# A change to a kernel

A Trainium2 kernel in Tile for eight cores. Each change is traced through the code before it is run; then its result is given, and at the end why.

## The inputs

From the reference program:

~~~python
kernel_name = 'mk_vit_tower_cls_d1_tok_img1024_r4_1e375f'
~~~

The reference program's inputs, by name, type and shape, before any split over the cores:

~~~text
x: bfloat16 [8, 512, 256, 4]
cls_tok: bfloat16 [1, 1, 256]
L0_tok_weight: bfloat16 [256, 4]
L0_tok_weighted_sum: bfloat16 [256, 256]
L0_attn_w_qkv: bfloat16 [768, 256]
L0_attn_b_qkv: bfloat16 [768]
L0_attn_w_out: bfloat16 [256, 256]
L0_attn_b_out: bfloat16 [256]
L0_ffn_W_router: bfloat16 [256, 8]
L0_ffn_W_gate: bfloat16 [8, 256, 512]
L0_ffn_b_gate: bfloat16 [8, 512]
L0_ffn_W_up: bfloat16 [8, 256, 512]
L0_ffn_b_up: bfloat16 [8, 512]
L0_ffn_W_out: bfloat16 [8, 512, 256]
L0_ffn_b_out: bfloat16 [8, 256]
~~~

## The kernel

This version passes the check below. Parts that the changes do not touch are left out, as marked.

~~~python
import numpy as np
import ml_dtypes
import concourse.bass as bass
from concourse import mybir
from concourse.libnrt import PhysicalAddress, logical_to_physical_core_id
from concourse.replica_groups import get_dma_mask_from_physical
BF = mybir.dt.bfloat16
F16 = mybir.dt.float16
U16 = mybir.dt.uint16
F32 = mybir.dt.float32
U32 = mybir.dt.uint32
I32 = mybir.dt.int32
ACT = mybir.ActivationFunctionType
OP = mybir.AluOpType
AX = mybir.AxisListType
NTOK = 513
NP = 528
NQ = 544
NG = 65
TT = 88
E = 8
HALVES = [(0, 257), (257, 271)]
NEWTON = 2
PIECES = [(0, 2), (2, 2), (4, 1), (5, 1)]
SENDS = [(0, 1), (1, 1), (2, 1), (4, 1), (3, 1), (5, 1)]
def input_shard_spec():
    return {"x": (("core_a", "core_b", "hbm"), None, None, None)}
def _consts():
    q = np.arange(128)
    ident = np.eye(128)
    blk = (q[:, None] // 16 == np.arange(8)[None, :]).astype(np.float64)
    iota8 = np.tile(np.arange(8)[None, :], (128, 1))
    d16 = (q[:, None] % 16 == np.arange(16)[None, :]).astype(np.float64)
    tri = (q[:, None] < q[None, :]).astype(np.float64)
    i128 = np.tile(q[None, :], (128, 1))
    i16 = np.tile(np.arange(16)[None, :], (128, 1))
    ct = np.tile((np.arange(8)[:, None] - np.arange(8)[None, :] + 6).reshape(1, 64), (128, 1))
    dec = np.tile(np.array([[0] + [-1] * 8]), (128, 1))
    return np.concatenate([ident, blk, iota8, d16, tri, i128, i16, ct, dec, q[:, None]], 1).astype(ml_dtypes.bfloat16)
def _consts16():
    q = np.arange(128)
    rep2 = 2.0 * (q[:, None] % 16 == q[None, :] % 16)
    itok = np.tile(1 + np.arange(NP)[None, :], (128, 1))
    tok = 1 + q[:, None] + TT * np.arange(6)[None, :]
    return np.concatenate([rep2, itok, tok], 1).astype(np.float16)
def kernel(tc, ins, outs):
    nc = tc.nc
    out = outs[0]
    pe, dve, act, pool = nc.tensor, nc.vector, nc.scalar, nc.gpsimd
    cnp = _consts()
    cdram = nc.inline_tensor(cnp, name="consts_tbl")
    cnp16 = _consts16()
    cdram16 = nc.inline_tensor(cnp16, name="consts16_tbl")
    with (
        tc.tile_pool(name="sb", bufs=1) as sb,
        tc.tile_pool(name="wk", bufs=2) as wk,
        tc.tile_pool(name="ps", bufs=4, space=bass.MemoryType.PSUM) as ps,
    ):
        def pst(name, tag="m"):
            return ps.tile([128, 512], F32, name=name, tag=tag, bufs=4 if tag == "m" else 2)
        def psb(name, tag="m"):
            return ps.tile([128, 1024], BF, name=name, tag=tag, bufs=4 if tag == "m" else 2)
        groups8 = [list(range(8))]
        mine = [sb.tile([TT, nt, 256], BF, name=f"mine{i}") for i, (t0, nt) in enumerate(SENDS)]
        with tc.manual_schedule():
            _compute(tc, nc, ins, cnp, cdram, cnp16, cdram16, sb, wk, pst, psb, mine)
        e01 = sb.tile([TT, 2, 8, 256], BF, name="every01", tag="u2")
        every = [e01[:, 0], e01[:, 1]] + [sb.tile([TT, 8, 256], BF, name=f"every{i + 2}", tag=t)[:] for i, t in enumerate(("u3", "eC", "hc", "kd"))]
# ... lines 69 to 90 left out
def _compute(tc, nc, ins, cnp, cdram, cnp16, cdram16, sb, wk, pst, psb, mine):
    pe, dve, act, pool = nc.tensor, nc.vector, nc.scalar, nc.gpsimd
    if True:
        xs = sb.tile([128, 4, 1024], BF, name="xs", tag="u2")
        xin = ins["x"].rearrange("a (t p) i d -> p (a t) (i d)", p=128)
        cst = sb.tile([128, cnp.shape[1]], BF, name="cst")
        ws = sb.tile([128, 2, 256], BF, name="ws")
        wd = sb.tile([128, 2, 4], BF, name="wd")
# ... lines 99 to 101 left out
        for t in range(2):
            pool.dma_start(out=xs[:, t, :], in_=xin[:, t, :])
        for t in range(2, 4):
            nc.sync.dma_start(out=xs[:, t, :], in_=xin[:, t, :])
# ... lines 106 to 115 left out
        clsr = sb.tile([1, 256], BF, name="clsr")
        nc.sync.dma_start(out=clsr[:], in_=ins["cls_tok"].rearrange("a b c -> (a b) c"))
        wqkv = sb.tile([128, 6, 256], BF, name="wqkv", tag="wqkv")
        nc.sync.dma_start(out=wqkv[:], in_=ins["L0_attn_w_qkv"].rearrange("(k p) c -> p k c", p=128))
        wor = sb.tile([128, 2, 256], BF, name="wor")
        nc.sync.dma_start(out=wor[:], in_=ins["L0_attn_w_out"].rearrange("(k p) c -> p k c", p=128))
        bqkv = ins["L0_attn_b_qkv"]
        bq = sb.tile([8, 32], BF, name="bq")
        nc.sync.dma_start(out=bq[:], in_=bqkv[0:256].rearrange("(h c) -> h c", c=32))
        bkv = sb.tile([16, 2, 16], BF, name="bkv")
        nc.sync.dma_start(out=bkv[:], in_=bqkv[256:768].rearrange("(t h c) -> h t c", t=2, c=16))
        bo = sb.tile([1, 256], BF, name="bo")
        nc.sync.dma_start(out=bo[:], in_=ins["L0_attn_b_out"].rearrange("(a c) -> a c", a=1))
        wr = sb.tile([128, 2, 8], BF, name="wr")
        nc.sync.dma_start(out=wr[:], in_=ins["L0_ffn_W_router"].rearrange("(k p) e -> p k e", p=128))
        bgu = sb.tile([64, 128], BF, name="bgu")
        nc.sync.dma_start(out=bgu[0:32, :], in_=ins["L0_ffn_b_gate"].rearrange("e (m p) -> (e m) p", p=128))
        nc.sync.dma_start(out=bgu[32:64, :], in_=ins["L0_ffn_b_up"].rearrange("e (m p) -> (e m) p", p=128))
        bout = sb.tile([8, 256], BF, name="bout")
        nc.sync.dma_start(out=bout[:], in_=ins["L0_ffn_b_out"][:, :])
        wg = sb.tile([128, E, 2, 512], BF, name="wg")
        wu = sb.tile([128, E, 2, 512], BF, name="wu")
        wf = sb.tile([128, E, 4, 256], BF, name="wf")
        c16 = sb.tile([128, cnp16.shape[1]], F16, name="c16")
# ... lines 140 to 143 left out
        bge = sb.tile([8, 8, 128], BF, name="bge")
# ... lines 145 to 149 left out
        warm = sb.tile([128, 512], BF, name="warm")
# ... lines 151 to 154 left out
        ones = sb.tile([128, 128], BF, name="ones")
        dve.memset(ones[:], 1.0 / 256.0)
        act.preload_act_table_set("natural_log_exp_and_others")
        eps1 = sb.tile([128, 1], F32, name="eps1")
        dve.memset(eps1[:], 1e-5)
        nones = sb.tile([128, 128], BF, name="nones")
        dve.memset(nones[:], -1.0 / 256.0)
        onesb = sb.tile([TT, 128], BF, name="onesb")
        dve.memset(onesb[:], 1.0)
        onerow = sb.tile([1, 208], BF, name="onerow")
        dve.memset(onerow[:], 1.0)
        xT = sb.tile([128, 8, NP], BF, name="xT", tag="u3")
        dve.memset(xT[:, :, 0:1], 0.0)
        dve.memset(xT[:, :, NTOK:NP], 0.0)
        hn = sb.tile([128, 2, NQ], BF, name="hn")
        dve.memset(hn[:, :, NP:NQ], 0.0)
        wo = sb.tile([128, 2, 512], BF, name="wo")
        pool.memset(wo[:], 0.0)
        for k in range(2):
            for d2 in range(2):
                pool.tensor_copy(out=wo[:, k, 128:384].rearrange("p (j e) -> p j e", e=16)[:, :, d2 * 8:d2 * 8 + 8],
                                 in_=wor[:, k, :].rearrange("p (j e) -> p j e", e=16)[:, :, d2:16:2])
        hnp = sb.tile([128, 1 + NP, 2], BF, name="hnp")
        o9 = sb.tile([TT, 9], I32, name="o9")
        h1b, hlo, sq2 = [], [], []
        one32 = sb.tile([128, 1], F32, name="one32")
        for pi, (t0, nt) in enumerate(PIECES):
            cn = nt * TT
            for nm, lst in (("h1b", h1b), ("hlo", hlo), ("sqb", sq2)):
                lst.append(sb.tile([128, 2, cn + 40], BF, name=f"{nm}{pi}"))
        def pads():
            pool.memset(hnp[:, 0:1, :], 0.0)
            pool.memset(o9[:], 0)
            pool.memset(one32[:], 1.0)
            for pi, (t0, nt) in enumerate(PIECES):
                for lst in (h1b, hlo, sq2):
                    pool.memset(lst[pi][:, :, nt * TT:nt * TT + 40], 0.0)
        dg = sb.tile([128, 2, 4, 128], BF, name="dg")
        wdf = sb.tile([128, 2, 4], F32, name="wdf")
        dve.tensor_copy(out=wdf[:], in_=wd[:])
        for d in range(4):
            dve.tensor_scalar(out=dg[:, 0, d, :], in0=ident, scalar1=wdf[:, 0, d:d + 1], scalar2=None, op0=OP.mult)
            act.mul(dg[:, 1, d, :], ident, wdf[:, 1, d:d + 1])
        wemb = sb.tile([128, 2, 4, 256], BF, name="wemb", tag="wemb")
        for oc in range(2):
            for ic in range(2):
                p = pst("wembp")
                pe.matmul(p[:, :], lhsT=ws[:, oc, ic * 128:(ic + 1) * 128], rhs=dg[:, oc].rearrange("p d o -> p (d o)"), start=True, stop=True)
                eng = act.copy if ic == 0 else dve.tensor_copy
                eng(out=wemb[:, ic, :, oc * 128:(oc + 1) * 128], in_=p[:, :].rearrange("p (d o) -> p d o", d=4))
        h32 = sb.tile([128, 2, NP], F32, name="h32")
        h16 = sb.tile([128, 2, NP], BF, name="h16")
        for t in range(4):
            p = psb("xtp")
            xv = xs[:, t, :].rearrange("p (i d) -> p i d", d=4)
            for ic in range(2):
                for d in range(4):
                    k = ic * 4 + d
                    pe.transpose(p[:, k * 128:(k + 1) * 128], xv[:, ic * 128:(ic + 1) * 128, d], ident)
            eng = act.copy if t % 2 == 1 else dve.tensor_copy
            eng(out=xT[:, :, 1 + t * 128:1 + (t + 1) * 128], in_=p[:, :].rearrange("p (k n) -> p k n", k=8))
        def embed(c0, cn, oc):
            p = pst("hp")
            for k in range(8):
                pe.matmul(p[:, 0:cn], lhsT=wemb[:, k // 4, k % 4, oc * 128:(oc + 1) * 128], rhs=xT[:, k, c0:c0 + cn],
                          start=(k == 0), stop=(k == 7 and c0 > 0), skip_group_check=True)
            if c0 == 0:
                pe.matmul(p[:, 0:1], lhsT=clsr[0:1, oc * 128:(oc + 1) * 128], rhs=onerow[:, 0:1], start=False, stop=True, skip_group_check=True)
            act.copy(out=h16[:, oc, c0:c0 + cn], in_=p[:, 0:cn])
            dve.tensor_copy(out=h32[:, oc, c0:c0 + cn], in_=p[:, 0:cn])
        def ln_var(sq, nt, tag):
            var = pst("var", tag)
            for t in range(nt):
                for oc in range(2):
                    pe.matmul(var[0:TT, t:t + 1], lhsT=sq[:, oc, t * TT:(t + 1) * TT], rhs=ones[:, 0:1], start=(oc == 0), stop=(oc == 1), skip_group_check=True)
            return var
        def rstd(var, eps, *outs):
            lv_ = wk.tile([TT, 6], F32, name="lnv")
            act.activation(lv_[:], var[0:TT, 0:6], ACT.Ln, bias=eps) if eps is not None else act.activation(lv_[:], var[0:TT, 0:6], ACT.Ln)
            for o in outs:
                act.activation(o, lv_[:], ACT.Exp, scale=-0.5)
        def ln_bcast(rs, t0, nt, tag):
            rb = pst("rb", tag)
            for t in range(nt):
                for k in range(2):
                    pe.matmul(rb[:, t * TT:(t + 1) * TT], lhsT=rs[:, k, t0 + t:t0 + t + 1].to_broadcast([TT, 128]), rhs=ident[0:TT, 0:TT], start=(k == 0), stop=(k == 1), skip_group_check=True)
            return rb[:, 0:nt * TT].unsqueeze(1).to_broadcast([128, 2, nt * TT])
        hc1 = sb.tile([128, 2, NP], F32, name="hc1", tag="hc")
        sq1 = sb.tile([128, 2, NP], BF, name="sq1", tag="sq")
        def mean1(c0, cn):
            mean = pst("mean", "t")
            for oc in range(2):
                pe.matmul(mean[:, 0:cn], lhsT=ones[:], rhs=h16[:, oc, c0:c0 + cn], start=(oc == 0), stop=(oc == 1))
            return mean
        def center1(mean, c0, cn):
            dve.tensor_tensor(out=hc1[:, :, c0:c0 + cn], in0=h32[:, :, c0:c0 + cn], in1=mean[:, 0:cn].unsqueeze(1).to_broadcast([128, 2, cn]), op=OP.subtract)
        def square1(c0, cn):
            act.activation(sq1[:, :, c0:c0 + cn], hc1[:, :, c0:c0 + cn], ACT.Square)
        sets = [(s, 128 + 16 * s) for s in range(16)] + [(16 + s, 16 * s - 128) for s in range(9, 16)]
        wsh = sb.tile([128, 23, 256], BF, name="wsh", tag="wsh")
        wpos = {sid: j for j, (sid, _) in enumerate(sets)}
        def windows(a, eng, tag="t"):
            grp = sets[a:a + 4]
            n = len(grp)
            p = psb("wop", tag)
            for j, (sid, off) in enumerate(grp):
                for oc in range(2):
                    pe.transpose(p[:, j * 256 + oc * 128:j * 256 + (oc + 1) * 128], wo[:, oc, off:off + 128], ident)
            if eng is None:
                return lambda e: e(out=wsh[:, a:a + n, :], in_=p[:, 0:n * 256].rearrange("p (s c) -> p s c", s=n))
            eng(out=wsh[:, a:a + n, :], in_=p[:, 0:n * 256].rearrange("p (s c) -> p s c", s=n))
        embed(*HALVES[0], 0)
# ... lines 267 to 271 left out
        square1(*HALVES[0])
        windows(20, act.copy, "acc")
        mb = mean1(*HALVES[1])
        center1(mb, *HALVES[1])
        square1(*HALVES[1])
        wrh = sb.tile([128, 2, 8], BF, name="wrh")
        wrl = sb.tile([128, 2, 8], BF, name="wrl")
        wrf = sb.tile([128, 2, 8], F32, name="wrf")
        def router_weights():
            p = pst("wrm", "t")
            for kc in range(2):
                pe.matmul(p[:, 0:8], lhsT=nones[:], rhs=wr[:, kc, :], start=(kc == 0), stop=(kc == 1), skip_group_check=True)
            dve.tensor_tensor(out=wrf[:], in0=p[:, 0:8].unsqueeze(1).to_broadcast([128, 2, 8]), in1=wr[:], op=OP.add)
            dve.tensor_copy(out=wrh[:], in_=wrf[:])
            dve.tensor_tensor(out=wrl[:], in0=wrf[:], in1=wrh[:], op=OP.subtract)
        wqT = sb.tile([128, 2, 256], BF, name="wqT")
        wkT = sb.tile([128, 2, 16, 2, 16], BF, name="wkT")
        wvT = sb.tile([128, 2, 16, 16], BF, name="wvT")
        wtp = []
        for kc in range(2):
# ... lines 292 to 295 left out
            if kc == 0:
                windows(0, dve.tensor_copy, "acc")
                windows(4, dve.tensor_copy, "m")
        tokf = sb.tile([TT, 6], F32, name="tokf")
        dve.tensor_copy(out=tokf[:], in_=tokv[0:TT, :])
        iopf = sb.tile([128, 1], F32, name="iopf")
        dve.tensor_copy(out=iopf[:], in_=iop)
        epsr = sb.tile([1, 12], BF, name="epsr")
        ehi = float(ml_dtypes.bfloat16(1e-5))
        dve.memset(epsr[:, 0:6], ehi)
        dve.memset(epsr[:, 6:12], 1e-5 - ehi)
        lvp = psb("lvp", "acc")
        pe.transpose(lvp[0:16, 0:16], bkv[:, 1, :], ident[0:16, 0:16])
        var1 = ln_var(sq1, 6, "acc")
        for kc, p in enumerate(wtp):
            act.copy(out=wqT[:, kc, :], in_=p[:, 0:256])
            for dup in range(2):
                act.copy(out=wkT[:, kc, :, dup, :], in_=p[:, 256:512].rearrange("c (g d) -> c g d", d=16))
            if kc == 0:
                rs1 = wk.tile([TT, 2, 6], BF, name="lnrs")
                y1 = wk.tile([TT, 6], F32, name="lny1")
                rstd(var1, eps1[0:TT, :], rs1[:, 0, :], y1[:])
                dve.tensor_tensor(out=rs1[:, 1, :], in0=y1[:], in1=rs1[:, 0, :], op=OP.subtract)
            act.copy(out=wvT[:, kc].rearrange("c d g -> c g d"), in_=p[:, 512:768].rearrange("c (g d) -> c g d", d=16))
        windows(8, act.copy, "m")
        rbb = [ln_bcast(rs1, t0, 3, "m") for t0 in (0, 3)]
        blkf = sb.tile([128, 8], F32, name="blkf")
        dve.tensor_copy(out=blkf[:], in_=blk)
        lq = sb.tile([8, 4, 32], BF, name="lq")
        dve.tensor_copy(out=lq[:], in_=bq[:].unsqueeze(1).to_broadcast([8, 4, 32]))
        lk = sb.tile([16, 8, 16], BF, name="lk")
        dve.tensor_copy(out=lk[:], in_=bkv[:, 0, :].unsqueeze(1).to_broadcast([16, 8, 16]))
        lvt = sb.tile([16, 16], BF, name="lvt")
        dve.tensor_copy(out=lvt[:], in_=lvp[0:16, 0:16])
        par16 = sb.tile([16, 2], F32, name="par16")
        dve.tensor_reduce(out=par16[:], in_=d16[0:16, :].rearrange("p (a t) -> p t a", t=2), axis=AX.X, op=OP.add)
        lv = sb.tile([16, 4, 2, 16], BF, name="lv")
        for d2 in range(2):
            dve.tensor_scalar(out=lv[:, :, d2, :], in0=lvt[:].unsqueeze(1).to_broadcast([16, 4, 16]), scalar1=par16[:, d2:d2 + 1], scalar2=None, op0=OP.mult)
            pair = sb.tile([16, 8], BF, name="pair")
        dve.tensor_tensor(out=pair[:], in0=d16[0:16, 0:16:2], in1=d16[0:16, 1:16:2], op=OP.add)
        for r, c0 in zip(rbb, (0, 3 * TT)):
            cn = 3 * TT
            dve.tensor_tensor(out=hn[:, :, c0:c0 + cn], in0=hc1[:, :, c0:c0 + cn], in1=r, op=OP.mult)
        bT = sb.tile([128, 32], F32, name="bT")
        p = pst("btp", "acc")
        pe.matmul(p[:, 0:8], lhsT=lq[:].rearrange("k a b -> k (a b)"), rhs=ident[0:8, 0:8], start=True, stop=True, skip_group_check=True)
        pe.matmul(p[:, 8:24], lhsT=lk[:].rearrange("k a b -> k (a b)"), rhs=ident[0:16, 0:16], start=True, stop=True, skip_group_check=True)
        pe.matmul(p[:, 24:32], lhsT=lv[:].rearrange("k a b c -> k (a b c)"), rhs=pair[:], start=True, stop=True, skip_group_check=True)
        dve.tensor_copy(out=bT[:], in_=p[:, 0:32])
        boT = sb.tile([128, 2], F32, name="boT")
        p = pst("bop", "acc")
        for oc in range(2):
            pe.matmul(p[:, oc:oc + 1], lhsT=bo[0:1, oc * 128:(oc + 1) * 128], rhs=onerow[:, 0:1], start=True, stop=True, skip_group_check=True)
        dve.tensor_copy(out=boT[:], in_=p[:, 0:2])
        bguT = sb.tile([128, 64], F32, name="bguT")
        p = psb("bgp", "t")
        pe.transpose(p[:, 0:64], bgu[:, :], ident[0:64, 0:64])
        act.copy(out=bguT[:], in_=p[:, 0:64])
        router_weights()
        nident = sb.tile([128, 128], BF, name="nident")
        act.mul(nident[:], ident, -1.0)
        windows(12, dve.tensor_copy, "m")
        qd = sb.tile([128, 136, 8], BF, name="qd")
        kd = sb.tile([128, 136, 16], BF, name="kd")
        vd = sb.tile([128, 130, 8], BF, name="vd")
        qx = sb.tile([128, 136, 8, 8], BF, name="qx", tag="u1")
        vx = sb.tile([128, 130, 8, 8], BF, name="vx", tag="u2")
        hv = [hn[:, kc, :].rearrange("p (a v b) -> p a v b", v=4, b=4) for kc in range(2)]
        def qkv(nheads, per, width, boff, wsel, rsel, dst, on_act):
            for i, b0 in enumerate(range(0, nheads, per)):
                nb = min(per, nheads - b0)
                p = pst("qkv")
                n = nb * width
                for hh in range(nb):
                    for kc in range(2):
                        for v in range(4):
                            pe.matmul(p[32 * v:32 * v + 32, hh * width:(hh + 1) * width], lhsT=wsel(kc, b0 + hh), rhs=rsel(kc, v),
                                      start=(kc == 0), stop=(kc == 1), skip_group_check=True, tile_position=(0, 32 * v))
                if on_act[i]:
                    for hh in range(nb):
                        act.activation(dst[:, :, b0 + hh], p[:, hh * width:(hh + 1) * width], ACT.Identity, bias=bT[:, boff + b0 + hh:boff + b0 + hh + 1])
                else:
                    dve.tensor_tensor(out=dst[:, :, b0:b0 + nb].rearrange("p g h -> p h g"), in0=p[:, 0:n].rearrange("p (h i) -> p h i", i=width),
                                      in1=bT[:, boff + b0:boff + b0 + nb].unsqueeze(2).to_broadcast([128, nb, width]), op=OP.add)
                yield
        for _ in qkv(8, 3, 136, 0, lambda kc, h: wqT[:, kc, 32 * h:32 * h + 32], lambda kc, v: hv[kc][:, :, v, :], qd, (0, 0, 0)):
            pass
        pool.tensor_scalar(out=qx[:, :, 7, :], in0=qd[:], scalar1=blkf[:, 7:8], scalar2=None, op0=OP.mult)
        for k in range(7):
            dve.tensor_scalar(out=qx[:, :, k, :], in0=qd[:], scalar1=blkf[:, k:k + 1], scalar2=None, op0=OP.mult)
        for _ in qkv(16, 3, 136, 8, lambda kc, h: wkT[:, kc, h].rearrange("c a d -> c (a d)"), lambda kc, v: hv[kc][:, :, v, :], kd, (1, 1, 1, 1, 0, 0)):
            pass
        vs = qkv(8, 3, 130, 24, lambda kc, h: wvT[:, kc, 2 * h:2 * h + 2, :].rearrange("c a d -> c (a d)"), lambda kc, v: hn[:, kc, v:v + 517:4], vd, (1, 1, 0))
        qxv = qx[:].rearrange("p g a b -> p g (a b)")
        vxv = vx[:].rearrange("p g a b -> p g (a b)")
        for oc in range(2):
            pool.tensor_scalar(out=h32[:, oc, :], in0=h32[:, oc, :], scalar1=boT[:, oc:oc + 1], scalar2=None, op0=OP.add)
        pads()
        blocks = ((0, 6), (6, 12), (12, 17))
        oall = sb.tile([128, 16, NG], BF, name="oall")
        st = [{} for _ in blocks]
        def scores(j, half):
            t0, t1 = blocks[j]
            if half == 0:
                st[j].update(s=pst("s"), m=(t1 - t0) * 4, nb=t1 - t0)
            s_ = st[j]["s"]
            for t in (range(t0, t0 + 3) if half == 0 else range(t0 + 3, t1)):
                for b in range(4):
                    for sp in range(2):
                        g = (2 * t + sp) * 4 + b
                        c = ((t - t0) * 4 + b) * 16
                        pe.matmul(s_[64 * sp:64 * sp + 64, c:c + 16], lhsT=qxv[:, g, :], rhs=kd[:, g, :], start=(t == t0 and b == 0), stop=False,
                                  skip_group_check=True, tile_position=(0, 64 * sp))
        def rowmax(j):
            m = st[j]["m"]
            mx = wk.tile([128, 24], BF, name="smx")
            dve.tensor_reduce(out=mx[:, 0:m], in_=st[j]["s"][:, 0:m * 16].rearrange("p (i g) -> p i g", g=16), axis=AX.X, op=OP.max)
            st[j]["mx"] = mx
        def expo(j):
            m, s_ = st[j]["m"], st[j]["s"]
            pe.matmul(s_[:, 0:m * 16].rearrange("p (i g) -> p i g", g=16), lhsT=nident[:], rhs=st[j]["mx"][:, 0:m].unsqueeze(2).to_broadcast([128, m, 16]), start=False, stop=True, skip_group_check=True)
            pex = wk.tile([128, 24, 16], BF, name="pex", bufs=3)
            act.activation(pex[:, 0:m], s_[:, 0:m * 16].rearrange("p (i g) -> p i g", g=16), ACT.Exp, scale=1.0 / 16.0)
            st[j]["pex"] = pex
        def sums(j):
            m, pex = st[j]["m"], st[j]["pex"]
            zs = st[j]["zs"] = wk.tile([128, 24], F32, name="zs", bufs=3)
            dve.tensor_reduce(out=zs[:, 0:m], in_=pex[:, 0:m], axis=AX.X, op=OP.add)
            dve.reciprocal(out=zs[:, 0:m], in_=zs[:, 0:m])
        def norm(j):
            m, pex, zs = st[j]["m"], st[j]["pex"], st[j]["zs"]
            pn = wk.tile([128, 24, 2, 16], BF, name="pn", bufs=3)
            dve.tensor_tensor(out=pn[:, 0:m], in0=pex[:, 0:m].unsqueeze(2).to_broadcast([128, m, 2, 16]), in1=zs[:, 0:m].unsqueeze(2).unsqueeze(3).to_broadcast([128, m, 2, 16]), op=OP.mult)
            st[j]["pn"] = pn
        def transp(j):
            nb, pn = st[j]["nb"], st[j]["pn"]
            tp = psb("tp", "t")
            for t in range(nb):
                pe.transpose(tp[:, t * 128:(t + 1) * 128], pn[:, 4 * t:4 * t + 4].rearrange("p a b c -> p (a b c)"), ident)
            pt = wk.tile([128, 6, 128], BF, name="ptile")
            act.copy(out=pt[:, 0:nb, :], in_=tp[:, 0:nb * 128].rearrange("p (t c) -> p t c", c=128))
            st[j]["pt"] = pt
        def attend(j):
            t0, t1 = blocks[j]
            pt = st[j]["pt"]
            ov = pst("ov", "acc")
            i0, i1 = 4 * t0, min(4 * t1, NG)
            for t in range(t0, t1):
                for k8 in range(8):
                    kap = 8 * t + k8
                    if kap >= 2 * NG:
                        continue
                    i, s = kap // 2, kap % 2
                    pe.matmul(ov[64 * s:64 * s + 64, (i - i0) * 16:(i - i0 + 1) * 16], lhsT=vxv[:, kap, :], rhs=pt[:, t - t0, k8 * 16:(k8 + 1) * 16],
                              start=True, stop=True, skip_group_check=True, tile_position=(0, 64 * s))
            st[j].update(ov=ov, i0=i0, i1=i1)
        def oall_copy(j):
            ov, i0, i1 = st[j]["ov"], st[j]["i0"], st[j]["i1"]
            n = min(i1, NG - 1) - i0
            dve.tensor_copy(out=oall[:, :, i0:i0 + n], in_=ov[:, 0:n * 16].rearrange("p (i h) -> p h i", h=16))
            if i0 + n < i1:
                act.mul(oall[:, :, NG - 1], ov[:, n * 16:(n + 1) * 16], blkf[:, 0:1])
        def heat(*ws):
            p = pst("heat")
            for w in ws:
                pe.matmul(p[:, 0:w], lhsT=warm[:, 0:128], rhs=warm[:, 0:w], start=True, stop=True, skip_group_check=True)
        def vxa(k):
            act.mul(vx[:, :, k, :], vd[:], blkf[:, k:k + 1])
        def vxd(k):
            dve.tensor_scalar(out=vx[:, :, k, :], in0=vd[:], scalar1=blkf[:, k:k + 1], scalar2=None, op0=OP.mult)
        next(vs)
        next(vs)
        scores(0, 0)
        scores(0, 1)
        rowmax(0)
        next(vs)
        for k in (0, 1):
            pool.tensor_scalar(out=vx[:, :, k, :], in0=vd[:], scalar1=blkf[:, k:k + 1], scalar2=None, op0=OP.mult)
        vxd(2)
        vxd(3)
        expo(0)
        scores(1, 0)
        scores(1, 1)
        vxa(5)
        sums(0)
        rowmax(1)
        norm(0)
        heat(512, 512)
        expo(1)
        vxa(6)
        vxa(7)
        scores(2, 0)
        scores(2, 1)
        sums(1)
        vxd(4)
        rowmax(2)
        heat(512, 256)
        transp(0)
        heat(512)
        norm(1)
        expo(2)
        w16 = windows(16, None, "m")
        transp(1)
        w16(act.copy)
        attend(0)
        sums(2)
        norm(2)
        heat(512)
        transp(2)
        attend(1)
        oall_copy(0)
        attend(2)
        oall_copy(1)
        oall_copy(2)
        heat(512, 512, 512)
        rows = [(t0 * TT, nt * TT) for (t0, nt) in PIECES]
        NPC = len(PIECES)
        hc2 = sb.tile([128, 2, NP], F32, name="hc2", tag="hc")
        h1f = sb.tile([128, 2, NP], F32, name="h1f", tag="u2")
        jobs = []
        for h in range(16):
            for par in range(2):
                s = (h + 8 * par) % 16
                base = 32 * h + (h + 8 * par) // 16
                jobs.append((h, par, s, base, 33 if par == 0 else 32))
                if s > 8:
                    jobs.append((h, par, 16 + s, base + 1, 32))
        ys = [None] * NPC
        def yview(pi):
            return ys[pi][:, :].rearrange("p (o n) -> p o n", o=2)[:, :, 0:rows[pi][1]]
        def cols(a, pi):
            c0, cn = rows[pi]
            return a[:, :, c0:c0 + cn]
        def body(a, pi):
            return a[pi][:, :, 0:rows[pi][1]]
        def outproj(pi):
            c0, cn = rows[pi]
            y = ys[pi] = pst("y")
            first = True
            for oc in range(2):
                yo = oc * 256
                for (h, par, sid, r0, nu) in jobs:
                    lo, hi = max(r0, c0), min(r0 + nu, c0 + cn)
                    if lo < hi:
                        a = par + 2 * (lo - r0)
                        n = hi - lo
                        pe.matmul(y[:, yo + lo - c0:yo + hi - c0], lhsT=wsh[:, wpos[sid], oc * 128:(oc + 1) * 128], rhs=oall[:, (h % 2) * 8 + h // 2, a:a + 2 * (n - 1) + 1:2],
                                  start=first, stop=False, skip_group_check=True)
                        first = False
                        yield
                if c0 + cn > NTOK:
                    pe.matmul(y[:, yo + NTOK - c0:yo + cn], lhsT=warm[0:8, 0:128], rhs=warm[0:8, 0:c0 + cn - NTOK], start=False, stop=False, skip_group_check=True)
        means = {}
        def h1v(pi):
            return cols(h1f, pi)
        def add_out(pi):
            dve.tensor_tensor(out=h1v(pi), in0=yview(pi), in1=cols(h32, pi), op=OP.add)
            act.copy(out=body(h1b, pi), in_=h1v(pi))
        def low_out(pi, eng):
            eng.tensor_tensor(out=body(hlo, pi), in0=h1v(pi), in1=body(h1b, pi), op=OP.subtract)
        def add_out_dve(pi):
            dve.tensor_tensor(out=body(h1b, pi), in0=yview(pi), in1=cols(h32, pi), op=OP.add)
            dve.tensor_tensor(out=h1v(pi), in0=yview(pi), in1=cols(h32, pi), op=OP.add)
        def mean_out(pi):
            c0, cn = rows[pi]
            m = means[pi] = pst("mean", "m")
            for kc in range(2):
                pe.matmul(m[:, 0:cn], lhsT=nones[:], rhs=h1b[pi][:, kc, 0:cn], start=(kc == 0), stop=(kc == 1), skip_group_check=True)
        def center_out(pi):
            c0, cn = rows[pi]
            dve.tensor_tensor(out=cols(hc2, pi), in0=h1v(pi), in1=means[pi][:, 0:cn].unsqueeze(1).to_broadcast([128, 2, cn]), op=OP.add)
        def center_pool(pi):
            c0, cn = rows[pi]
            ms = wk.tile([128, 176], F32, name="rbs")
            act.copy(out=ms[:, 0:cn], in_=means[pi][:, 0:cn])
            pool.tensor_tensor(out=cols(hc2, pi), in0=h1v(pi), in1=ms[:, 0:cn].unsqueeze(1).to_broadcast([128, 2, cn]), op=OP.add)
        def square_out(pi):
            act.activation(body(sq2, pi), cols(hc2, pi), ACT.Square)
        NV = [TT] * 5 + [NTOK - 5 * TT]
        mx = sb.tile([TT, 6, 8], F32, name="mx")
        ix = sb.tile([TT, 6, 8], U32, name="ix")
        oh = sb.tile([TT, 2, 6, 8], BF, name="oh")
        oht = sb.tile([TT, 2, 6, 8], F16, name="oht")
        ohm = sb.tile([TT, 2, 6, 8], F32, name="ohm")
        rf = sb.tile([TT, 2, 6], F32, name="rf")
        asl = sb.tile([TT, 2, 6, 128], F16, name="asl", tag="wemb")
        adl = sb.tile([TT, 2, 6, 128], F16, name="adl", tag="wqkv")
        zps = [None] * NPC
        lgb = []
        def logits(pi):
            nt = PIECES[pi][1]
            p = zps[pi] = pst("lg", "t" if pi < 2 else "m")[:, 0:32]
            terms = ((h1b, wrh), (h1b, wrl), (hlo, wrh))
            for j in range(nt):
                n = 0
                for a, w in terms:
                    for kc in range(2):
                        pe.matmul(p[:, j * 8:j * 8 + 8], lhsT=a[pi][:, kc, j * TT:j * TT + 128], rhs=w[:, kc, :], start=(n == 0), stop=(n == 2 * len(terms) - 1), skip_group_check=True)
                        n += 1
        def tops(pi):
            j0, nt = PIECES[pi]
            for j in range(nt):
                dve.max(out=mx[:, j0 + j, :], in_=zps[pi][0:TT, j * 8:j * 8 + 8])
        def choices(pi):
            j0, nt = PIECES[pi]
            for j in range(nt):
                dve.max_index(out=ix[:, j0 + j, :], in_max=mx[:, j0 + j, :], in_values=zps[pi][0:TT, j * 8:j * 8 + 8])
        def chosen():
            dve.tensor_tensor(out=oh[:], in0=iota8[0:TT, :].unsqueeze(1).unsqueeze(2).to_broadcast([TT, 2, 6, 8]),
                              in1=ix[:, :, 0:2].rearrange("p j k -> p k j").unsqueeze(3).to_broadcast([TT, 2, 6, 8]), op=OP.is_equal)
        cum = pst("cum", "acc")
        var = pst("var", "acc")
        cst0 = [True]
        def cmm(o, lhsT, rhs):
            pe.matmul(o, lhsT=lhsT, rhs=rhs, start=cst0[0], stop=False, skip_group_check=True)
            cst0[0] = False
        def cumsum(js):
            for j in js:
                v = NV[j]
                for k in range(2):
                    cmm(cum[:, j * 8:j * 8 + 8], tri[0:v, :], oh[0:v, k, j, :])
                if j < 5:
                    for k in range(2):
                        cmm(cum[:, (j + 1) * 8:48].rearrange("p (j e) -> p j e", e=8), onesb[:, :], oh[:, k, j:j + 1, :].to_broadcast([TT, 5 - j, 8]))
        def totals():
            n = 0
            for j in range(6):
                for k in range(2):
                    pe.matmul(var[:, 64:72], lhsT=onesb[0:NV[j], :], rhs=oh[0:NV[j], k, j, :], start=(n == 0), stop=(n == 11), skip_group_check=True)
                    n += 1
        osq = sb.tile([TT, 4, 128], F32, name="osq", tag="sq")
        def onehots_act(dst, v, between=None):
            for i, (k, j) in enumerate(((1, 2), (1, 3))):
                act.activation(osq[:, i, :], i128[0:TT, :], ACT.Square, scale=-1.0, bias=v[:, k, j:j + 1])
                if i == 0 and between is not None:
                    between()
            act.activation(dst[:, 1, 2:4, :], osq[:, 0:2, :], ACT.Relu, scale=-1.0, bias=one32[0:TT, :])
        def onehots_pool(dst, v):
            for k in range(2):
                pool.tensor_scalar(out=dst[:, k, 5, :], in0=i128[0:TT, :], scalar1=v[:, k, 5:6], scalar2=None, op0=OP.is_equal)
        def onehots(dst, v, full):
            for k, j in ((0, 0), (1, 0), (0, 2), (0, 4), (1, 4)):
                n = 1 if j == 4 and not full else 2
                dve.tensor_tensor(out=dst[:, k, j:j + n, :], in0=i128[0:TT, :].unsqueeze(1).to_broadcast([TT, n, 128]), in1=v[:, k, j:j + n].unsqueeze(2).to_broadcast([TT, n, 128]), op=OP.is_equal)
                yield
        def rank(between):
            cv = cum[0:TT, 0:48].rearrange("p (j e) -> p j e", e=8).unsqueeze(1).to_broadcast([TT, 2, 6, 8])
            tmp = wk.tile([TT, 2, 6, 8], F32, name="rtmp")
            dve.tensor_tensor(out=tmp[:], in0=cv, in1=oh[:], op=OP.mult)
            yield
            dve.tensor_reduce(out=rf[:], in_=tmp[:], axis=AX.X, op=OP.add)
            yield
            dve.tensor_tensor(out=oht[:], in0=oh[:], in1=tokf[:].unsqueeze(1).unsqueeze(3).to_broadcast([TT, 2, 6, 8]), op=OP.mult)
            yield
            onehots_act(asl, rf, between)
            onehots_pool(asl, rf)
            yield from onehots(asl, rf, False)
        stmp = sb.tile([TT, 2, 6, 9], F32, name="stmp")
        bt = sb.tile([TT, 2, 6, 8], F16, name="bt")
        btk = sb.tile([TT, 2, 6, 8], F16, name="btk")
        btw = sb.tile([TT, 2, 6, 8], F16, name="btw")
        ohw = sb.tile([TT, 2, 6, 8], F16, name="ohw")
        e9 = sb.tile([TT, 9], F32, name="e9")
        xs_ = sb.tile([128, 16], F32, name="xslot")
        wsl = sb.tile([128, 16], F32, name="wslot")
        idx = sb.tile([128, 16, 8], U16, name="idx")
        nov = sb.tile([TT, 1], I32, name="nov")
        eti = sb.tile([TT, 8], I32, name="eti")
        ohe = sb.tile([8, 8], BF, name="ohe")
        biasd = sb.tile([128, 8, 8], F32, name="biasd")
        hga = sb.tile([128, 16, 128, 2], BF, name="hga", tag="eC")
        hg = [hga[:, t] for t in range(16)]
        def slotsum(a, b, p):
            n = 0
            for j in range(6):
                for k in range(2):
                    pe.matmul(p, lhsT=a[0:NV[j], k, j, :], rhs=b[0:NV[j], k, j, :], start=(n == 0), stop=(n == 11), skip_group_check=True)
                    n += 1
        def rows_of(t0):
            pool.indirect_copy(hga[:, t0:t0 + 4].rearrange("p t n k -> p (t n) k"), hnp[:, :, :], idx[:, t0:t0 + 4, :].rearrange("p t g -> p (t g)"), i_know_this_is_slow=True)
        def indices(a, b, o, p, q):
            slotsum(a, b, p)
            xb = wk.tile([128, 8, 8], F16, name="xb")
            dve.tensor_tensor(out=xb[:], in0=p.unsqueeze(2).to_broadcast([128, 8, 8]), in1=blk.unsqueeze(1).to_broadcast([128, 8, 8]), op=OP.mult)
            yield
            pe.matmul(q, lhsT=rep2, rhs=xb[:].rearrange("p t g -> p (t g)"), start=True, stop=True, skip_group_check=True)
# ... lines 683 to 687 left out
            yield
            act.copy(out=xs_[:, o:o + 8], in_=p)
            yield
        def overflow():
            cv = cum[0:TT, 0:48].rearrange("p (j e) -> p j e", e=8).unsqueeze(1).to_broadcast([TT, 2, 6, 8])
            rk = wk.tile([TT, 2, 6], I32, name="rk")
            rlo = wk.tile([TT, 2, 6], F32, name="rlo")
            rhi = wk.tile([TT, 2, 6], I32, name="rhi")
            yi = wk.tile([TT, 8], I32, name="yi")
# ... lines 697 to 701 left out
            yield
            dve.scalar_tensor_tensor(out=rlo[:], in0=rhi[:], scalar=-128.0, in1=rf[:], op0=OP.mult, op1=OP.add)
            onehots_act(adl, rlo)
            yield
            dve.tensor_tensor_scan(out=e9[:], data0=dec9[0:TT, :], data1=o9[:], initial=7.0, op0=OP.add, op1=OP.add)
            dve.scalar_tensor_tensor(out=ohm[:], in0=cv, scalar=128.0, in1=oh[:], op0=OP.is_ge, op1=OP.mult)
            dve.tensor_tensor(out=stmp[:, :, :, 8], in0=ix[:, :, 0:2].rearrange("p j k -> p k j"), in1=rhi[:], op=OP.add)
            ad = onehots(adl, rlo, True)
            next(ad)
            dve.tensor_tensor(out=stmp[:].rearrange("p k j e -> p (k j) e")[:, :, 0:8], in0=ohm[:].rearrange("p k j e -> p (k j) e"), in1=e9[:, 0:8].unsqueeze(1).to_broadcast([TT, 12, 8]), op=OP.mult)
            next(ad)
            ts = wk.tile([TT, 2, 6], F32, name="ts")
# ... lines 714 to 716 left out
            next(ad)
            dve.tensor_tensor(out=btk[:], in0=bt[:], in1=tokf[:].unsqueeze(1).unsqueeze(3).to_broadcast([TT, 2, 6, 8]), op=OP.mult)
            next(ad)
            yield
        def spare():
            cmpt = wk.tile([TT, 8, 8], F32, name="cmpt")
            et = wk.tile([TT, 8], F32, name="et")
            dve.tensor_tensor(out=cmpt[:], in0=e9[:, 1:9].unsqueeze(1).to_broadcast([TT, 8, 8]), in1=ctab[0:TT, :].rearrange("p (t e) -> p t e", e=8), op=OP.is_le)
            yield
            dve.tensor_reduce(out=et[:], in_=cmpt[:], axis=AX.X, op=OP.add)
            yield
            dve.tensor_scalar(out=ohe[:], in0=et[0:8, :], scalar1=7.0, scalar2=iopf[0:8, :], op0=OP.min, op1=OP.is_equal)
            dve.tensor_scalar(out=eti[:], in0=et[:], scalar1=7.0, scalar2=None, op0=OP.min)
            dve.tensor_scalar(out=nov[:], in0=e9[:, 8:9], scalar1=1.0, scalar2=None, op0=OP.add)
            yield
        def bias_d():
            p = pst("bdp", "t")[:, 0:64]
            for g in range(8):
                pe.matmul(p[:, g * 8:(g + 1) * 8], lhsT=bge[:, g, :], rhs=ohe[:], start=True, stop=True, skip_group_check=True)
            act.copy(out=biasd[:].rearrange("p g t -> p (g t)"), in_=p)
        ewT = sb.tile([8, NP], BF, name="ewT")
        ow = sb.tile([TT, 6, 8], BF, name="ow")
        ow2 = sb.tile([TT, 2, 6, 8], BF, name="ow2")
        def weights(y32):
            ex = wk.tile([TT, 6, 8], F32, name="ex")
            pool.tensor_tensor(out=ex[:], in0=mx[:], in1=mx[:, :, 0:1].to_broadcast([TT, 6, 8]), op=OP.subtract)
            pool.tensor_tensor(out=ex[:], in0=ex[:], in1=y32[:].unsqueeze(2).to_broadcast([TT, 6, 8]), op=OP.mult)
            yield
            th = wk.tile([TT, 6, 8], F32, name="th")
            act.activation(th[:], ex[:], ACT.Tanh, scale=0.5)
            yield
            dn = wk.tile([TT, 6, 8], F32, name="dn")
            dve.tensor_scalar(out=dn[:], in0=th[:], scalar1=-0.5, scalar2=0.5, op0=OP.mult, op1=OP.add)
            yield
            dve.reciprocal(out=dn[:], in_=dn[:])
            dve.tensor_scalar(out=ex[:], in0=dn[:], scalar1=-1.0, scalar2=None, op0=OP.add)
            yield
            z = wk.tile([TT, 6], F32, name="z")
            dve.tensor_reduce(out=z[:], in_=ex[:], axis=AX.X, op=OP.add)
            den = wk.tile([TT, 6], F32, name="den")
            dve.scalar_tensor_tensor(out=den[:], in0=z[:], scalar=1e-8, in1=dn[:, :, 1], op0=OP.mult, op1=OP.add)
            dve.reciprocal(out=den[:], in_=den[:])
            yield
            w12 = wk.tile([TT, 2, 6], F32, name="w12")
            pool.tensor_tensor(out=w12[:], in0=ex[:, :, 0:2].rearrange("p j k -> p k j"), in1=den[:].unsqueeze(1).to_broadcast([TT, 2, 6]), op=OP.mult)
            w8 = w12[:].unsqueeze(3).to_broadcast([TT, 2, 6, 8])
            pool.tensor_tensor(out=ohw[:], in0=oh[:], in1=w8, op=OP.mult)
            pool.tensor_tensor(out=btw[:], in0=bt[:], in1=w8, op=OP.mult)
            pool.tensor_tensor(out=ow2[:], in0=oh[:], in1=w8, op=OP.mult)
            pool.tensor_tensor(out=ow[:], in0=ow2[:, 0], in1=ow2[:, 1], op=OP.add)
            yield
        def weights_pe():
            p = pst("wsp", "t")
            slotsum(asl, ohw, p[:, 0:8])
            slotsum(adl, btw, p[:, 8:16])
            act.copy(out=wsl[:], in_=p[:, 0:16])
            q = psb("ewtp", "t")
            for j in range(6):
                pe.transpose(q[0:8, j * TT:(j + 1) * TT], ow[:, j, :], ident[0:TT, 0:TT])
            act.copy(out=ewT[:], in_=q[0:8, 0:NP])
        def hnv(c0, cn):
            return hnp[:, 1 + c0:1 + c0 + cn, :].rearrange("p n k -> p k n")
        def ln2_rb(t0, nt):
            rb = pst("rb", "t")
            for t in range(nt):
                pe.matmul(rb[:, t * TT:(t + 1) * TT], lhsT=rs2[:, t0 + t:t0 + t + 1].to_broadcast([TT, 128]), rhs=ident[0:TT, 0:TT], start=True, stop=True, skip_group_check=True)
            return rb
        def ln2_hn(t0, nt):
            c0, cn = t0 * TT, nt * TT
            rb = ln2_rb(t0, nt)
            dve.tensor_tensor(out=hnv(c0, cn), in0=hc2[:, :, c0:c0 + cn], in1=rb[:, 0:cn].unsqueeze(1).to_broadcast([128, 2, cn]), op=OP.mult)
        def ln2_hn_pool(t0, nt):
            c0, cn = t0 * TT, nt * TT
            rb = ln2_rb(t0, nt)
            rbs = wk.tile([128, 176], F32, name="rbs")
            act.copy(out=rbs[:, 0:cn], in_=rb[:, 0:cn])
            pool.tensor_tensor(out=hnv(c0, cn), in0=hc2[:, :, c0:c0 + cn], in1=rbs[:, 0:cn].unsqueeze(1).to_broadcast([128, 2, cn]), op=OP.mult)
        def ln2_var():
            for i in range(2):
                pe.matmul(var[:, 0:6], lhsT=onerow[0:1, 0:128], rhs=epsr[0:1, 6 * i:6 * i + 6], start=(i == 0), stop=False, skip_group_check=True)
            for pi, (t0, nt) in enumerate(PIECES):
                for j in range(nt):
                    for oc in range(2):
                        pe.matmul(var[:, t0 + j:t0 + j + 1], lhsT=sq2[pi][:, oc, j * TT:j * TT + 128], rhs=ones[:, 0:1], start=False, stop=(oc == 1), skip_group_check=True)
        def rstd2(var):
            rstd(var, None, rs2[:], y32[:])
            yield
        def run(g, n=None):
            k = 0
            for _ in g:
                k += 1
                if n is not None and k >= n:
                    return
        def take(g, n=1):
            for _ in range(n):
                next(g, None)
        def zip_run(*gs):
            gs = list(gs)
            while gs:
                for g in list(gs):
                    try:
                        next(g)
                    except StopIteration:
                        gs.remove(g)
        dummy = []
        def warmup(n, w=512):
            if not dummy:
                dummy.append(pst("warmps"))
            for _ in range(n):
                pe.matmul(dummy[0][:, 0:w], lhsT=warm[:, 0:128], rhs=warm[:, 0:w], start=True, stop=True, skip_group_check=True)
        rs2 = wk.tile([TT, 6], BF, name="lnrs2")
        y32 = wk.tile([TT, 6], F32, name="y32")
        sld = wk.tile([1, 8], F32, name="sld")
# ... lines 830 to 836 left out
        low_out(1, dve)
        low_out(2, pool)
        run(outproj(3))
        logits(0)
# ... lines 841 to 866 left out
        def root():
            take(nr)
# ... lines 869 to 893 left out
        def load_regs():
            _, r = nc.values_load_multi_w_load_instructions(eti[0:1, 0:8], engines=[mybir.EngineType.PE], min_val=0, max_val=7,
                                                            skip_runtime_bounds_check_because="the expert index is a count of eight comparisons, clamped to 7")
            regs.extend(r)
        def load_count():
            return nc.values_load(nov[0:1, 0:1], engines=[mybir.EngineType.PE, mybir.EngineType.Activation, mybir.EngineType.DVE], min_val=0, max_val=8,
                                  skip_runtime_bounds_check_because="the count of 128-row tiles beyond one per expert is at most 8")
        eoa = sb.tile([128, 16, 256], BF, name="eoa", tag="wsh")
        sma = sb.tile([128, 16, NP], BF, name="sma", tag="u1")
# ... lines 903 to 906 left out
        def wsel(w, t, a, sl):
            if t < 8:
                return w[:, t, a, sl]
            return w[:, bass.ds(regs[t - 8], 1), a, sl].rearrange("p a b -> p (a b)")
        def bias(t, g):
            if t < 8:
                c = (g // 4) * 32 + t * 4 + g % 4
                return bguT[:, c:c + 1]
            return biasd[:, g, t - 8:t - 7]
        ndown = [0]
        eopof = {}
        def down_mm(t):
            for mc in range(4):
                pe.matmul(eopof[t][:, 0:256], lhsT=hus[t][:, mc, :], rhs=wsel(wf, t, mc, slice(0, 256)), start=(mc == 0), stop=(mc == 3), skip_group_check=True)
                yield
        def down_bank(t):
            eopof[t] = eops[ndown[0] % len(eops)]
            ndown[0] += 1
            return down_mm(t)
        def down_act(t):
            act.copy(out=eo[t], in_=eopof[t][:, 0:256])
        def down(t):
            run(down_bank(t))
            down_act(t)
        def spread(t, eng):
            eng.tensor_scalar(out=sm[t], in0=itok, scalar1=xs_[:, t:t + 1], scalar2=wsl[:, t:t + 1], op0=OP.is_equal, op1=OP.mult)
        def bank(name):
            return pst(name, "m")
        def gates_mm(t):
            p = sgs[t]
            for mc in range(4):
                for kc in range(2):
                    pe.matmul(p[:, mc * 128:(mc + 1) * 128], lhsT=wsel(wg, t, kc, slice(mc * 128, (mc + 1) * 128)), rhs=hg[t][:, :, kc], start=(kc == 0), stop=(kc == 1), skip_group_check=True)
                    yield
        def gates(t):
            sgs[t] = bank("pg")
            return gates_mm(t)
        def gates_act(t):
            p = sgs[t]
            sg = sgs[t] = wk.tile([128, 4, 128], BF, name="sg", bufs=4)
            for mc in range(4):
                act.activation(sg[:, mc, :], p[:, mc * 128:(mc + 1) * 128], ACT.Silu, bias=bias(t, mc))
        def ups_mm(t):
            p = hus[t]
            for mc in range(4):
                for kc in range(2):
                    pe.matmul(p[:, mc * 128:(mc + 1) * 128], lhsT=wsel(wu, t, kc, slice(mc * 128, (mc + 1) * 128)), rhs=hg[t][:, :, kc], start=(kc == 0), stop=(kc == 1), skip_group_check=True)
                    yield
        def ups(t):
            hus[t] = bank("pu")
            return ups_mm(t)
        def ups_dve(t):
            p = hus[t]
            hu = hus[t] = wk.tile([128, 4, 128], BF, name="hu", bufs=6)
            for mc in range(4):
                dve.scalar_tensor_tensor(out=hu[:, mc, :], in0=p[:, mc * 128:(mc + 1) * 128], scalar=bias(t, 4 + mc), in1=sgs[t][:, mc, :], op0=OP.add, op1=OP.mult)
                yield
        accs = []
        srow = [(t0 * TT, nt * TT) for (t0, nt) in SENDS]
        NSD = len(SENDS)
        def hview(pi):
            t0, nt = SENDS[pi]
            q = max(i for i in range(NPC) if PIECES[i][0] <= t0)
            lo = (t0 - PIECES[q][0]) * TT
            return h1b[q][:, :, lo:lo + nt * TT]
        def pieces(a, dc):
            return a[:, :].rearrange("p (h n) -> p h n", n=256)[:, :, dc * TT:(dc + 1) * TT]
        def last_rows():
            return accs[2][0:NTOK - 5 * TT, 256:384]
# ... lines 976 to 988 left out
        def acc_bias():
            accs.extend([pst("acc0", "t"), pst("acc1", "t")])
            for b in range(2):
                accumulate(b, bout, ewT[:, :], True)
            yield
            accs.append(eops.pop(0))
            accumulate(2, bout, ewT[:, :], True)
            pe.matmul(last_rows(), lhsT=hview(5)[:, 1, 0:NTOK - 5 * TT], rhs=ident, start=False, stop=False, skip_group_check=True)
        def scols(pi):
            c0, cn = srow[pi]
            return c0, min(cn, NTOK - c0)
        def accv(pi, dc):
            n = scols(pi)[1]
            a, o = (accs[0], 432) if pi == 5 else (accs[pi % 3], 256 * (pi // 3) + dc * TT)
            return a[:, o:o + n]
        def combine_all(t):
            for b in range(3):
                accumulate(b, eo[t], sm[t], False)
        def combine_mm(pi, t, dc):
            c0, n = scols(pi)
            pe.matmul(accv(pi, dc), lhsT=eo[t][:, dc * 128:(dc + 1) * 128], rhs=sm[t][:, c0:c0 + n], start=False, stop=False, skip_group_check=True)
        def combine(pi):
# ... lines 1011 to 1015 left out
            fo = wk.tile([128, 2, 176], BF, name="fo")
# ... lines 1017 to 1020 left out
            for dc in range(2):
                pe.transpose(p[0:n, dc * 128:(dc + 1) * 128], fo[:, dc, 0:n], ident)
            act.copy(out=mine[pi][:, 0, :], in_=p[0:n, 0:256])
            yield
        def combine_last(pi):
            c0, n = scols(pi)
            fo = wk.tile([128, 2, 176], BF, name="fo")
# ... lines 1028 to 1032 left out
            for i, t in enumerate(CORDER):
                pe.matmul(last_rows(), lhsT=sm[t][:, c0:c0 + n], rhs=eo[t][:, 128:256], start=False, stop=False, skip_group_check=True)
                if i == 9:
                    p = psb("fot", "m")
                    pe.transpose(p[0:n, 0:128], fo[:, 0, 0:n], ident)
                    act.copy(out=mine[pi][0:n, 0, 0:128], in_=p[0:n, 0:128])
                yield
            act.copy(out=mine[pi][0:n, 0, 128:256], in_=last_rows())
        eops = [pst("eop0", "acc"), pst("eop1", "acc")]
        U = [(0, 1), (2, 3), (4, 8), (5, 9), (6, 10), (7, 11)]
        CORDER = [0, 1, 2, 3, 8, 4, 9, 5, 10, 6, 7, 11]
        def noop():
            pass
# ... lines 1046 to 1097 left out
        def spread_dve():
            if sq:
                spread(sq.pop(0), dve)
        def spread2():
            spread_dve()
            spread_dve()
        def wm():
            weights_pe()
            for t in CORDER[:4]:
                spread(t, pool)
            rows_of(12)
        pair(U[2], U[1], dv=(lambda: take(wts, 3), noop, noop))
        pair(U[3], U[2], mid=wm, dv=(noop, noop, spread_dve))
        novr = load_count()
# ... lines 1112 to 1117 left out
        def extra(u):
            pair(u, None)
            for t in u:
                spread(t, dve)
                down(t)
            for t in u:
                combine_all(t)
# ... lines 1125 to 1138 left out
~~~

## The check

Each version is built for the chip and then run in the instruction-level simulator with its race detector on. The run must end, and the outputs must be finite and agree with the reference within bounds. A version can fail by a data race, a semaphore race, a deadlock, NaN or inf, wrong values, a read of memory that it has not written, or a refusal by the build. The simulator fills memory that was never written with NaN and refuses most reads of bytes that still belong to an earlier tile. Tile gives a tile its slot at its first write; tiles of one tag take their slots in the order in which the code first writes them, while other ready work may be reordered; a deadlock over slots is found when the kernel is built. The race detector takes semaphore waits and drains, with what follows from them, as order. Queue order serves between TensorE's matmuls and transposes, except in the row-tile case below; on another engine it does not order a compute instruction's write after an earlier compute instruction's read, whatever the distance. It also counts as data races, when nothing orders them, two engines on one PSUM bank and 32-partition quadrant, reads included; two matmuls from different row tiles of one tiling mode into one bank and quadrant; and two Pool instructions in which different Q7 cores both read or both write the same 16 partitions, the cores being counted from each operand's start partition. A wait on an engine's compute instruction covers its earlier compute instructions. Most reads of SBUF or PSUM bytes last written under another tensor's name are refused, padding included.

## Change 1, to the kernel above

~~~diff
--- before.py
+++ after.py
@@ -418,10 +418,12 @@
             pex = wk.tile([128, 24, 16], BF, name="pex", bufs=3)
             act.activation(pex[:, 0:m], s_[:, 0:m * 16].rearrange("p (i g) -> p i g", g=16), ACT.Exp, scale=1.0 / 16.0)
             st[j]["pex"] = pex
-        def sums(j):
+        def sums(j, between=None):
             m, pex = st[j]["m"], st[j]["pex"]
             zs = st[j]["zs"] = wk.tile([128, 24], F32, name="zs", bufs=3)
             dve.tensor_reduce(out=zs[:, 0:m], in_=pex[:, 0:m], axis=AX.X, op=OP.add)
+            if between is not None:
+                between()
             dve.reciprocal(out=zs[:, 0:m], in_=zs[:, 0:m])
         def norm(j):
             m, pex, zs = st[j]["m"], st[j]["pex"], st[j]["zs"]
@@ -470,39 +472,38 @@
         scores(0, 1)
         rowmax(0)
         next(vs)
-        for k in (0, 1):
-            pool.tensor_scalar(out=vx[:, :, k, :], in0=vd[:], scalar1=blkf[:, k:k + 1], scalar2=None, op0=OP.mult)
+        heat(512)
+        pool.tensor_scalar(out=vx[:, :, 0, :], in0=vd[:], scalar1=blkf[:, 0:1], scalar2=None, op0=OP.mult)
         vxd(2)
         vxd(3)
         expo(0)
         scores(1, 0)
         scores(1, 1)
         vxa(5)
-        sums(0)
         rowmax(1)
+        sums(0, lambda: vxd(1))
         norm(0)
-        heat(512, 512)
+        heat(512, 256)
         expo(1)
         vxa(6)
-        vxa(7)
         scores(2, 0)
         scores(2, 1)
-        sums(1)
-        vxd(4)
         rowmax(2)
-        heat(512, 256)
+        heat(512)
         transp(0)
+        sums(1, lambda: vxd(4))
+        norm(1)
+        heat(256)
+        expo(2)
+        vxa(7)
+        w16 = windows(16, None, "m")
         heat(512)
-        norm(1)
-        expo(2)
-        w16 = windows(16, None, "m")
         transp(1)
-        w16(act.copy)
         attend(0)
         sums(2)
         norm(2)
-        heat(512)
         transp(2)
+        w16(act.copy)
         attend(1)
         oall_copy(0)
         attend(2)
~~~

### Trace

1. Hunks, in order.
 - `sums` gains `between=None`, called after the reduce into `zs` and before the in-place reciprocal. It touches SBUF `pex` (read), `zs` (tag zs, 3 bufs) and whatever the callback touches.
 - The Pool loop over `(0, 1)` becomes one Pool op for k=0, with a `heat(512)` put before it (a new PSUM tile, tag "m").
 - `sums(0)` moves behind `rowmax(1)` and carries `vxd(1)`. The next heat shrinks from 512,512 to 512,256.
 - `vxa(7)` moves behind `expo(2)`. `sums(1)` with `vxd(4)` moves behind `rowmax(2)` and `transp(0)`.
 - The heat after `rowmax(2)` loses its 256 part and the heat after `transp(0)` becomes `heat(256)` behind `norm(1)`. A `heat(512)` sits behind `windows(16, None, "m")`, and the heat after `norm(2)` goes.
 - `w16(act.copy)` moves from after `transp(1)` to after `transp(2)`. No shape changes.

2. Are all eight k slices of `vx` still written before `attend(0)` reads `vxv[:, kap, :]`? The matmul takes 64 columns, a by b, so it needs every k. The new writers are Pool k=0; DVE k=2, 3, then 1 (inside `sums(0)`) and 4 (inside `sums(1)`); ACT k=5, 6, 7. That is eight slices, each written once. The last written in code order is `vxa(7)`, after `expo(2)` and before `transp(1)` and `attend(0)`. No slice stays unwritten, and every write precedes the read in the trace, so the dependency tracking sees read after write.

3. Is `vd` complete for them? `vs` has three steps of heads 3, 3, 2. The third `next(vs)` stands before the Pool op and before every `vxd` and `vxa`. `blkf` was written much earlier by DVE. The k=1 slice moving from Pool to DVE has bf16 input, a [128,1] fp32 scalar and SBUF bf16 output, the same form as `vxd(2)`. All operands start at partition 0, so no quadrant mismatch exists. The slices are disjoint bytes, so Pool, DVE and ACT writes do not collide.

4. `vx` shares tag u2 with `xs`, `h1f` and later `e01`. Its first write is still the Pool k=0 op, after `xs` has had its transposes and before `h1f` is written in `add_out`. The order of first writes under u2 is unchanged.

5. Does the callback break `zs`? For j=0 DVE does reduce into `zs`, `vxd(1)`, reciprocal of `zs`, then `norm(0)` reads `zs`. `vxd(1)` touches `vx`, `vd` and `blkf` only. The Trainium skill warns that consecutive DVE ops are not safe for read after write without a semaphore; here the code sets no semaphore by hand, and Tile records each RAW and WAR from the accesses. An op placed between cannot remove that edge. `sums(2)` passes no callback and takes the default.

6. PSUM tag "m" has four slots; could the longer hold of the w16 tile lock them? New order of m tiles from the last part of `vs`: q1, q2, s0, q3, h1, s1, h2, s2, h3, h4, w16, h5, then the later 3×512 heat, then y tiles. Supposing the slots are taken in rotation from q1 = 0:
 - s0 in 2, q3 in 3, h1 in 0, s1 in 1. h1 needs q1 evacuated, by `on_act` = 1; s1 needs q2, likewise ACT. Both are emitted earlier.
 - h2 in 2 needs s0 free. Its last reader is the Exp of `expo(0)`, emitted before h2, and that Exp needs the PE matmul of `expo(0)`, ahead of h2 on the queue.
 - s2 in 3 needs q3 read by DVE in the third `next(vs)`, emitted earlier.
 - h3 in 0 needs h1, written by PE alone. h4 in 1 needs the Exp of `expo(1)`, emitted earlier.
 - w16 in 2 needs h2, PE alone. h5 in 3 needs s2's Exp in `expo(2)`, emitted just before.
 - The later heat takes 0, the next tile 1, and the one reusing slot 2 waits for `w16(act.copy)`, already emitted before `attend(1)`.
 No allocation waits for a reader written after it. At most s2, w16 and two heats are live at one time.

7. Is there a cross-engine cycle in the new queues? The new orders are:
 - PE: scores 0, q3, h1, expo0, scores 1, h2, expo1, scores 2, h3, transp0, h4, expo2, w16 transposes, h5, transp1, attend0, transp2, attend1, attend2.
 - ACT: Exp0, vxa5, Exp1, vxa6, tp0 copy, Exp2, vxa7, tp1 copy, tp2 copy, w16 copy, `act.mul` of `oall_copy(2)`.
 - DVE: rowmax0, q3 evacuation, vxd2, vxd3, rowmax1, reduce0, vxd1, recip0, norm0, rowmax2, reduce1, vxd4, recip1, norm1, reduce2, recip2, norm2, oall copies.
 PE's expo1 needs rowmax1, which needs scores 1, earlier on PE. PE's transp0 needs norm0, which needs Exp0. Exp2 follows the tp0 copy on ACT; that copy needs transp0, which precedes expo2 on PE. norm1 needs Exp1, early. transp2 needs norm2, which needs Exp2, which needs expo2. Every arrow points back in emission order, so no cycle forms.

8. Other rotating tags. `smx` has 2 slots: mx2 needs mx0's reader, the `expo(0)` matmul, emitted earlier. `pex`, `zs` and `pn` have 3 slots for three blocks. `ptile` has 2: the pt2 copy in `transp(2)` needs `attend(0)`, which stands before it both on PE and in code. "t" has 2: tp2 needs the tp0 copy, earlier. "acc" has 2: ov2 needs `oall_copy(0)`, placed before `attend(2)`.

9. Could `rowmax(1)` before `sums(0)` read s1 too early or meet a bank conflict? s1 is its own bank, both `scores(1, …)` calls precede it, and `expo(1)`'s accumulating matmul on s1 follows it. `rowmax(2)` likewise stands between `scores(2, 1)` and `expo(2)`. The heat matmuls go to their own tiles, and two live tiles never share a bank, so a heat start flag cannot clear bits of an open score group.

10. Does anyone read `wsh` windows 16 to 19 before the later copy? The printed reader of `wsh` is `outproj`, run after all of attention. The copy spans 4×256 = 1024 bf16, the full 2 KiB tile written by eight transposes, so no unwritten column is read. h5 lies in another slot and leaves those bytes alone.

11. Heat values: `heat(256)` reads `warm[:, 0:256]`, within 512 columns, and no instruction reads the result. The memset of `warm` is in a left-out line, but the kept heats already read the full width.

12. Weighing: no fault was found. The riskiest access is `attend(0)` reading `vx` with k=1 and k=4 now written inside `sums` and k=7 late on ACT; `vxa(7)` placed before `attend(0)` and the two lambdas before it close that. The next risk, the held w16 bank, is closed by `w16(act.copy)` preceding every reuse of its slot. The forecast is that the version runs to the end with unchanged values.

Verdict before the run: it passes the check (chance of passing: 95 in 100).

### Result

The version passed the check.

## Why change 1 passed

A near version read memory that it had not written, or went out of bounds:

~~~text
concourse.bass_interp.WorkerFailure: Worker process crashed during simulation: 1 (exit code 1), 2 (exit code 1), 3 (exit code 1), 4 (exit code 1), 5 (exit code 1), 6 (exit code 1), 7 (exit code 1), 8 (exit code 1)
Worker 1 raised RuntimeError: Attempt to read data for sbuf tensor vx_495 (id: 89) accessed memory that's potentially conflicting with
- xs_111 (line 94, id: 12)
(The other workers' errors are in this exception's `raised`, and on stderr.)
~~~

From that version to this one:

~~~diff
--- before.py
+++ after.py
@@ -482,5 +482,5 @@
         vxa(5)
         rowmax(1)
-        sums(0)
+        sums(0, lambda: vxd(1))
         norm(0)
         heat(512, 256)
@@ -501,5 +501,5 @@
         transp(1)
         attend(0)
-        sums(2, lambda: vxd(1))
+        sums(2)
         norm(2)
         transp(2)
~~~

The place most easily broken is the k=1 slice of `vx`, which this change takes from Pool and gives to DVE. `attend(0)` uses `lhsT=vxv[:, kap, :]`, all 64 columns of a and b, so all eight slices must have been written under the name `vx` before it.

In this version `sums(0, lambda: vxd(1))` writes slice 1 well before `attend(0)`. Slices 0, 2, 3, 5, 4, 6 and 7 also precede it: the Pool op, `vxd(2)`, `vxd(3)`, `vxa(5)`, the lambda in `sums(1, ...)`, `vxa(6)`, `vxa(7)`.

The near version had plain `sums(0)` and put the lambda in `sums(2, lambda: vxd(1))`, after `attend(0)`. Tile orders accesses as the code traces them, so that read had no earlier writer of slice 1 to wait for. `vx` shares tag `u2` with `xs`; the bytes of the slice that `attend(0)` reads (`kap` 0 to 47, inside the 8 KiB per partition of `xs`) therefore still belonged to `xs`, as the message says: a read of `vx_495` conflicting with `xs_111`. That the reader is the `attend(0)` matmul is likely; the message does not name the instruction.

The deciding rule, that most reads of bytes last written under another tensor's name are refused, comes from the stated check and the message. In the kernel before the change, the Pool loop over `(0, 1)` wrote slice 1 before `attend(0)`.

On a chip. No chip run of this version is shown, and a pass in the simulator leaves that open.

The trace in hindsight. The forecast was right. Step 2 decided it by listing a writer for each of the eight slices and placing each before `attend(0)`; step 12 named that same access as the riskiest.

Step 6 has one false count: "At most s2, w16 and two heats are live at one time." When h3 takes slot 0, s1 can still be waiting for the Exp of `expo(1)`, with s2 open and h2 in slot 2; the four slots can hold h3, s1, h2 and s2, so two score tiles can be live. The supposed rotation itself recounts correctly.

Step 11 rested on a left-out line for `warm`, and said so. The pass settles the doubts over slot deadlock and the late w16 copy.

To carry over. When per-slice writes of a tile that shares a tag are moved between engines or into callbacks, list every slice's writer and check that each stands, in code order, before the first instruction that reads the whole tile.
